# A change to a kernel

A Trainium2 kernel in raw Bass. Each change is traced through the code before it is run; then its result is given, and at the end why.

## The inputs

From the reference program:

~~~python
kernel_name = 'mk_prb_d2_jaxref_r8_7fa0b8'
~~~

The reference program's inputs, by name, type and shape:

~~~text
L0_attn_x: float32 [8, 512, 128]
L0_attn_Wk: float32 [128, 128]
L0_attn_Wq: float32 [128, 128]
L0_attn_Wv: float32 [128, 128]
L0_attn_Wo: float32 [128, 128]
L0_attn_bo: float32 [128]
L0_attn_kln_w: float32 [8]
L0_attn_kln_b: float32 [8]
L0_attn_qln_w: float32 [8]
L0_attn_qln_b: float32 [8]
L0_ffn_norm_gamma: float32 [128]
L0_ffn_slot_norm_gamma: float32 [128]
L0_ffn_slot_embeds: float32 [8, 64, 128]
L0_ffn_w1: float32 [8, 128, 512]
L0_ffn_b1: float32 [8, 512]
L0_ffn_w2: float32 [8, 512, 128]
L0_ffn_b2: float32 [8, 128]
L1_attn_w_q12: float32 [128, 256]
L1_attn_w_k12: float32 [128, 256]
L1_attn_w_v: float32 [128, 128]
L1_attn_lambda_q1: float32 [128]
L1_attn_lambda_k1: float32 [128]
L1_attn_lambda_q2: float32 [128]
L1_attn_lambda_k2: float32 [128]
L1_ffn_ln1_weight: float32 [128]
L1_ffn_ln1_bias: float32 [128]
L1_ffn_ln2_weight: float32 [128]
L1_ffn_ln2_bias: float32 [128]
L1_ffn_qkv_weight: float32 [256, 128]
L1_ffn_proj_weight: float32 [128, 128]
L1_ffn_router_weight: float32 [128, 8]
L1_ffn_moe_w1: float32 [8, 128, 512]
L1_ffn_moe_w2: float32 [8, 512, 128]
~~~

## The kernel

This version passes the check below. Parts that the changes do not touch are left out, as marked.

~~~python
from contextlib import ExitStack
import concourse.bass as bass
from concourse import mybir
ALU = mybir.AluOpType
ACT = mybir.ActivationFunctionType
# ... lines 6 to 11 stand in the diff
NT = T // P
TILES = B * NT
H, HD = 16, 8
ES, EXP, SLOTS = 512, 8, 64
HID = 512
NJ = HID // P
EPS = 1e-5
NEG = -1.0e30
KV, S1 = 8, 8
CAP = 1280
class Chain:
    def __init__(self, eng, sem):
        self.eng, self.sem, self.start, self.n, self.it, self.per = eng, sem, 0, 0, 0, 0
    def loop(self, it, per):
        self.start, self.n, self.it, self.per = self.start + self.n, 0, it, per
    def end_loop(self, times):
        assert self.n == self.per, (self.n, self.per)
        self.start, self.n, self.it, self.per = self.start + times * self.per, 0, 0, 0
    def link(self, ins):
        self.n += 1
        ins.then_inc(self.sem, 1)
        self.eng.wait_ge(self.sem, self.it * self.per + (self.start + self.n))
def at(half, par, per, n):
    return half * (2 * per) + (par * per + n)
G = 4
NG = H // G
SL = 32
class Rounds:
    def __init__(self, times, ahead, period, length, streams):
        items, self.early, self.period = [], set(), period
        for time, item in times:
            if time < ahead:
                time += length
                self.early.add(item)
            items.append((time, item))
        self.order = [item for _, item in sorted(items)]
        self.streams = {name: [x for x in self.order if belongs(x)] for name, belongs in streams.items()}
    def passed(self, stream, it, ahead, kind, g, i):
        item = (kind, g % self.period, i)
        names = self.streams[stream]
        back = ahead + g // self.period - (item in self.early)
        return it * len(names) + ((2 + back) * len(names) + names.index(item) + 1)
    def place_before(self, stream, item, step, first):
        names = self.streams[stream]
        n = names.index(item)
        if first:
            earlier = [x for x in names[n % step:n:step] if x in self.early]
            return (earlier[-1], False) if earlier else (None, False)
        if n >= step:
            return names[n - step], False
        return names[-1 - (len(names) - 1 - n) % step], True
    def value(self, stream, it, item, earlier):
        names = self.streams[stream]
        return it * len(names) + ((1 if earlier else 2) * len(names) + names.index(item) + 1)
class Skip:
    def __init__(self, rounds, eng, sem, stream, times=1):
        self.eng, self.sem, self.names, self.times = eng, sem, rounds.streams[stream], times
        self.early = rounds.early
        self.past(-len(self.names))
    def past(self, given):
        n = given
        while n < len(self.names) and (n < 0 or self.names[n] not in self.early):
            n += 1
        if n > given:
            if given > 0:
                self.eng.wait_ge(self.sem, self.times * (len(self.names) + given))
            self.eng.sem_inc(self.sem, self.times * (n - given))
    def after(self, item):
        self.past(self.names.index(item) + 1)
# ... lines 81 to 96 left out
B_ROUNDS = Rounds(item_times(), AHEAD, PG, 8 * PG, {
# ... lines 98 to 107 left out
def d_item_times():
    for b in range(2):
# ... lines 110 to 124 left out
        yield t0 + 4.8, ("ge", b, 0)
        yield t0 + 6.3, ("gs", b, 0)
        yield t0 + 9.3, ("gf", b, 0)
        yield t0 + 10.85, ("o", b, 0)
# ... lines 129 to 134 stand in the diff
          ln1w_in, ln1b_in, ln2w_in, ln2b_in, wqkv1_in, wproj_in, wr_in, mw1_in, mw2_in, out):
    ctx = ExitStack()
    with ctx:
        def sb(name, shape, dt=F32, at=None):
            return (at or ctx).enter_context(nc.sbuf_tensor(name, shape, dt))
        def sem(name):
            return ctx.enter_context(nc.semaphore(name))
        pair01 = [ctx.enter_context(nc.psum_tensor(f"banks{i}", [P, 2, 512], F32)) for i in range(4)]
        bank = [pair01[i // 2][:, i % 2, :] for i in range(8)]
        banks2 = [pair01[i][:] for i in range(3)]
        x = sb("x", [P, TILES, D])
        ident = sb("ident", [P, P])
        st = sb("st", [P, TILES, 2])
        sd = sb("sd", [P, TILES])
        rstd = sb("rstd", [P, TILES])
        bn6 = sb("bn6", [P, 8, 6])
# ... lines 151 to 153 left out
        turns = sem("turns")
# ... lines 155 to 160 left out
        s_out = sem("out_written")
# ... lines 162 to 248 left out
        Dm = lambda name, shape, dt=F32, at=memD: sb("D_" + name, shape, dt, at=at)
        y = Dm("y", [P, TILES + 2 * NT, D])
        ao = Dm("ao", [P, TILES, D])
# ... lines 252 to 257 stand in the diff
        wqkv1, wqk, wv = D1("wqkv1", [P, 2 * D]), D1("wqk", [P, 4 * D]), D1("wv", [P, D])
        lam = D1("lam", [P, 4, D])
        lms = D1("lms", [P, 6])
        rst2, var2 = D1("rst2", [P, TILES]), D1("var2", [P, TILES])
        ys, ly = D1("ys", [P, 2, NT, D]), D1("ly", [P, 2, NT, D])
        yT, lyT = D1("yT", [P, 2, T]), D1("lyT", [P, 2, T])
        qk = D1("qk", [P, 2, 4, T])
        vt = D1("vt", [P, 2, NT, D])
# ... lines 266 to 285 stand in the diff
        D_wf, D_oe = sem("D_weighed"), sem("D_outputs_out")
        D_ps, D_sr = sem("D_products"), sem("D_scores_summed")
        D_sub, D_se, D_pv, D_gr = sem("D_shifted"), sem("D_group_exp"), sem("D_value_products"), sem("D_group_done")
        D_rms, D_mxg = sem("D_rms"), sem("D_group_max")
        D_sq, D_end = sem("D_mean_squares"), sem("D_over")
        memD1.close()
# ... lines 292 to 322 stand in the diff
            for c in range(4):
                sp.dma_start(x[:, 8 * c:8 * c + 8, :], x_in[8 * c * P:(8 * c + 8) * P, :].rearrange(
# ... lines 325 to 334 left out
            def expert_weights(pr, par):
                sp.dma_start(w1[:, par, :], w1_in[bass.ds(pr * (2 * P) + par * P, P), :]).then_inc(C_w[par], 16)
# ... lines 337 to 361 left out
            def spread_keys(it, first):
                skips = [Skip(B_ROUNDS, sp, B_kp[g], f"K{g}", 64) for g in range(NG)] if first else None
# ... lines 364 to 381 left out
            for dst, src in ((ln1w, ln1w_in), (ln1b, ln1b_in), (ln2w, ln2w_in), (ln2b, ln2b_in)):
                sp.dma_start(dst[:], src.partition_broadcast(P)).then_inc(D_in, 16)
            sp.dma_start(wproj[:], wproj_in).then_inc(D_in, 16)
            sp.dma_start(wr[:], wr_in).then_inc(D_in, 16)
            sp.dma_start(wqkv1[:], wqkv1_in).then_inc(D_in, 16)
            sp.dma_start(wqk[:, 0:2 * D], wq12_in).then_inc(D_in, 16)
            sp.dma_start(wqk[:, 2 * D:4 * D], wk12_in).then_inc(D_in, 16)
# ... lines 389 to 405 stand in the diff
            own = Chain(pool, pool_own)
            g.memset(eps[:], EPS).then_inc(s_const, 1)
            own.link(g.memset(ident[:], 0.0))
            g.affine_select(out=ident[:], in_=ident[:], compare_op=ALU.not_equal, fill=1.0, base=0,
                            pattern=[[-1, P]], channel_multiplier=1).then_inc(s_const, 1)
            pool.wait_ge(C_os, TILES + 4)
# ... lines 412 to 414 left out
            own.link(g.affine_select(out=mask_q[:], in_=mask_q[:], compare_op=ALU.is_ge, fill=NEG, base=0,
                                     pattern=[[-1, P]], channel_multiplier=1))
            own.link(g.affine_select(out=mask_k[:], in_=mask_k[:], compare_op=ALU.is_ge, fill=NEG, base=0,
                                     pattern=[[1, P]], channel_multiplier=-1))
# ... lines 419 to 431 left out
            with pool.Fori(0, B // 2) as hb:
                own.loop(hb, 2 * 8)
                for par in range(2):
                    i0 = hb * (2 * NT) + par * NT
                    g_last = NG * par + NG - 1 - PG
                    for n, padded, ready in ((1, ks, B_ks), (0, qs, B_qs)):
                        pool.wait_ge(B_mf, B_ROUNDS.passed("misc", hb, False, "KZ"[1 - n], g_last, 0))
                        pool.sem_inc(turns, 1)
                        src = qkv[:, bass.ds(i0, NT), n * D:(n + 1) * D].rearrange("p t (h c) -> p t h c", c=HD)
# ... lines 441 to 455 left out
                        g.tensor_tensor(low, flat, dst[:, :, 0:HD].bitcast(F32), ALU.subtract).then_inc(ready, 1)
                        pool.wait_ge(ready, hb * 2 + (par + 1))
                    pool.wait_ge(B_pv, B_ROUNDS.passed("pv", hb, False, "pv", g_last, NT - 1))
                    pool.sem_inc(turns, 1)
# ... lines 460 to 464 left out
                    xb = x[:, bass.ds(i0, NT), :]
                    g.tensor_tensor(xb, xb, bo[:].unsqueeze(1).broadcast_to([P, NT, D]), ALU.add).then_inc(B_bo, 1)
            own.end_loop(B // 2)
            for ready in (B_ks, B_qs, B_v):
                pool.wait_ge(ready, B)
                pool.sem_inc(ready, 2)
# ... lines 471 to 476 stand in the diff
            g.memset(y[:, TILES:TILES + 2 * NT, :], 0.0).then_inc(D_wq, 1)
# ... lines 478 to 481 left out
            with pool.Fori(0, NT) as j:
                for par in range(2):
# ... lines 484 to 486 left out
                    for n, s_ in enumerate(SEEN[par]):
# ... lines 488 to 491 left out
                        pool.sem_inc(turns, 1)
# ... lines 493 to 501 left out
                    for n, s_ in enumerate(SEEN[par]):
# ... lines 503 to 505 left out
                        pool.sem_inc(turns, 1)
# ... lines 507 to 513 left out
            own.link(g.memset(tri[:], 1.0))
            own.link(g.memset(ones[:], 1.0))
            own.link(g.affine_select(out=tri[:], in_=tri[:], compare_op=ALU.is_gt, fill=0.0, base=0,
# ... lines 517 to 533 stand in the diff
            own = Chain(dve, dve_own)
            dve.wait_ge(s_w, 16 * 3)
            w8 = wqkv[:, 0:2 * D].rearrange("p (h c) -> p h c", c=HD)
            own.link(v.tensor_reduce(wsum[:], w8, X, ALU.add))
            own.link(v.tensor_scalar(wsum[:], wsum[:], -1.0 / HD, None, ALU.mult))
            v.tensor_tensor(w8, w8, wsum[:].unsqueeze(2).broadcast_to([P, 2 * H, HD]), ALU.add).then_inc(A_wc, 1)
# ... lines 540 to 547 left out
            v.tensor_copy(sd[:], st[:, :, 1]).then_inc(s_var, 1)
# ... lines 549 to 740 left out
            def dve_round_d(it, first):
                skips = {"s": Skip(D_ROUNDS, dve, D_mx, "s"), "c": Skip(D_ROUNDS, dve, D_df, "c"),
                         "o": Skip(D_ROUNDS, dve, D_oe, "o")} if first else None
                for item in D_ROUNDS.order:
# ... lines 745 to 789 left out
                    elif kind == "gv":
# ... lines 791 to 793 left out
                        v.tensor_reduce(gun[:, n, :], prodv[:, off:off + (s_ + 1) * P].rearrange("p (t c) -> p c t", c=P),
                                        X, ALU.add).then_inc(D_gr, 1)
# ... lines 796 to 805 left out
            with dve.Fori(0, B // 2) as it:
                own.loop(it, 2 * (NT * 2 + 3 + 1 + 2 + 1))
                dve_round_d(it, False)
            own.end_loop(B // 2)
            v.tensor_scalar(oms[:], oms[:], 1.0 / D, None, ALU.mult).then_inc(D_sq, 1)
# ... lines 811 to 903 stand in the diff
            own = Chain(act, act_own)
# ... lines 905 to 908 left out
            with act.Fori(0, B) as b:
                for t in range(NT + 1):
                    if t < NT:
                        act.wait_ge(A_xTp, b * NT + (t + 1))
                        act.wait_ge(A_qp, b * NT + (t + 1))
                        a.copy(xTA[:, t % 2, :], bank[t % 2][:, 0:P]).then_inc(A_xTs, 1)
# ... lines 915 to 930 left out
            with act.Fori(0, B // 2) as hb:
                for par in range(2):
                    def turned(k):
                        act.wait_ge(C_tp, at(hb, par, 9, k + 1) + 9)
                        src = bank[(9 * par + k) % 2][:]
# ... lines 936 to 1033 left out
            def act_round_d(it, first):
                skips = {"y": Skip(D_ROUNDS, act, D_ys, "y"), "misc": Skip(D_ROUNDS, act, D_me, "misc"),
                         "s": Skip(D_ROUNDS, act, D_ex, "s"), "T": Skip(D_ROUNDS, act, D_te, "T")} if first else None
                for item in D_ROUNDS.order:
# ... lines 1038 to 1043 left out
                    if kind == "y":
                        wait(D_mf, "misc", "Y", b - 2, 0)
                        i0 = (it + (item in D_ROUNDS.early)) * (2 * NT) + b * NT
# ... lines 1047 to 1057 left out
                    elif kind == "T":
                        wait(D_tf, "T", "T", b, n)
                        wait(D_wf, "w", "w", b - (n < 2), (n - 2) % NT)
                        a.copy(dfT[:, n % 2, :], bank[1][:]).then_inc(D_te, 1)
                    elif kind == "ge":
                        act.wait_ge(D_sub, at(it, b, 1, 1))
                        a.activation(sc[:], sc[:], ACT.Exp, scale=float(HD) ** -0.5).then_inc(D_se, 1)
# ... lines 1065 to 1071 left out
            a.activation(oms[:], oms[:], ACT.Sqrt, bias=eps[:, 0:1]).then_inc(D_rms, 1)
            with act.Fori(0, B // 2) as hb:
                for par in range(2):
                    act.wait_ge(F_aof, at(hb, par, 1, 1) + 2)
# ... lines 1076 to 1096 stand in the diff
            pe.wait_ge(s_const, 2)
            pe.wait_ge(A_wc, 1)
            pe.sem_inc(A_xTs, 2)
            pe.sem_inc(A_qs, 2)
            with pe.Fori(0, B) as b:
                for t in range(NT + 1):
                    if t < NT:
                        pe.wait_ge(A_xn, b * NT + (t + 1))
                        pe.wait_ge(A_xTs, b * NT + (t + 1))
                        t_.transpose(bank[t % 2][:, 0:P], xnA[:, t, :], ident[:]).then_inc(A_xTp, 1)
# ... lines 1107 to 1122 left out
            with pe.Fori(0, B // 2) as hb:
                for par in range(2):
                    def turn(k, blocks):
# ... lines 1126 to 1373 left out
            pe.wait_ge(F_const, 1)
            pe.sem_inc(F_ha, 2)
            pe.sem_inc(F_at, 2)
            with pe.Fori(0, B // 2) as hb:
                for par in range(2):
                    pe.wait_ge(F_ao, at(hb, par, 1, 1))
# ... lines 1380 to 1385 left out
                    for t in range(NT):
                        ins = t_.matmul(bank[2 + par][:, t * P:(t + 1) * P], aoT[:, par, t * P:(t + 1) * P], wproj[:],
# ... lines 1388 to 1437 stand in the diff
    c = np.ascontiguousarray
# ... lines 1439 to 1473 left out
~~~

## The check

Each version is built for the chip and then run in the instruction-level simulator with its race detector on. The run must end, and the outputs must be finite and agree with the reference within bounds. A version can fail by a data race, a semaphore race, a deadlock, NaN or inf, wrong values, a read of memory that it has not written, or a refusal by the build. The simulator fills memory that was never written with NaN and refuses most reads of bytes that still belong to an earlier tile. The race detector takes semaphore waits and drains, with what follows from them, as order. Queue order serves between TensorE's matmuls and transposes, except in the row-tile case below; on another engine it does not order a compute instruction's write after an earlier compute instruction's read, whatever the distance. It also counts as data races, when nothing orders them, two engines on one PSUM bank and 32-partition quadrant, reads included; two matmuls from different row tiles of one tiling mode into one bank and quadrant; and two Pool instructions in which different Q7 cores both read or both write the same 16 partitions, the cores being counted from each operand's start partition. A wait on an engine's compute instruction covers its earlier compute instructions. Most reads of SBUF or PSUM bytes last written under another tensor's name are refused, padding included.

## Change 1, to the kernel above

~~~diff
--- before.py
+++ after.py
@@ -6,6 +6,7 @@
 F32 = mybir.dt.float32
 F32R = mybir.dt.float32r
 BF16 = mybir.dt.bfloat16
+I32 = mybir.dt.int32
 X = mybir.AxisListType.X
 P = 128
 B, T, D = 8, 512, 128
@@ -129,6 +130,15 @@
 D_ROUNDS = Rounds(d_item_times(), 2.9, 2, 16, {
     "y": lambda x: x[0] == "y", "misc": lambda x: x[0] in "YPV", "s": lambda x: x[0] == "s",
     "c": lambda x: x[0] == "c", "T": lambda x: x[0] == "T", "w": lambda x: x[0] == "w", "o": lambda x: x[0] == "o"})
+def g_item_times():
+    for e in range(2):
+        for c, (turn, hidden, output) in enumerate(((-2.5, 0, 2), (-1.5, 1, 4), (-0.8, 3, 5))):
+            yield 6 * e + turn, ("t", e, c)
+            yield 6 * e + hidden, ("h", e, c)
+            yield 6 * e + output, ("y", e, c)
+G_ROUNDS = Rounds(g_item_times(), 0, 2, 12, {
+    "t": lambda x: x[0] == "t", "h": lambda x: x[0] == "h", "y": lambda x: x[0] == "y"})
+FQ = 4
 SEEN = ((0, 3, 4, 7), (1, 2, 5, 6))
 def build(nc, x_in, wqkv_in, wo_in, bo_in, qlnw_in, qlnb_in, klnw_in, klnb_in, gam_in, sgam_in, slots_in,
           w1_in, b1_in, w2_in, b2_in, wq12_in, wk12_in, wv_in, lams_in,
@@ -252,6 +262,8 @@
         ln1w, ln1b = Dm("ln1w", [P, D]), Dm("ln1b", [P, D])
         ln2w, ln2b = Dm("ln2w", [P, D]), Dm("ln2b", [P, D])
         wproj, wr = Dm("wproj", [P, D]), Dm("wr", [P, EXP])
+        od = Dm("od", [P, TILES, D])
+        drs = Dm("drs", [P, TILES])
         memD1 = ctx.enter_context(ExitStack())
         D1 = lambda name, shape, dt=F32: Dm(name, shape, dt, memD1)
         q1 = D1("q1", [P, TILES, 2 * D])
@@ -266,20 +278,19 @@
         pr_ = D1("pr", [P, 4, T])
         dmx, dsum = D1("dmx", [P, 4]), D1("dsum", [P, 4])
         dco = D1("dco", [P, 2, 2])
-        drs = D1("drs", [P, TILES])
         dfT = D1("dfT", [P, 2, T])
         prod = D1("prod", [P, 18 * P])
         oms = D1("oms", [P, TILES])
+        zeros = D1("zeros", [P, D])
         prq = D1("prq", [P, NT, D])
         prodv = D1("prodv", [P, 18 * P])
         sc = D1("sc", [P, 4, S1, H])
         smx, ssum = D1("smx", [P, 4, H]), D1("ssum", [P, 4, H])
         gun = D1("gun", [P, 4, D])
-        od = D1("od", [P, TILES, D])
         D_in, D_var, D_sd, D_lam, D_le = sem("D_in"), sem("D_var"), sem("D_sd"), sem("D_lam_sums"), sem("D_lam_exp")
         D_ly, D_lp, D_lt = sem("D_ly_ready"), sem("D_ly_turned"), sem("D_lyT_in_sbuf")
         D_gp, D_gq, D_wq = sem("D_q1_in_psum"), sem("D_q1_in_sbuf"), sem("D_wq_scaled")
-        D_ys = sem("D_y_placed")
+        D_ys, D_z = sem("D_y_placed"), sem("D_rows_cleared")
         D_mf, D_me = sem("D_misc_full"), sem("D_misc_empty")
         D_sf, D_mx, D_ex = sem("D_scores"), sem("D_max"), sem("D_exp")
         D_df, D_tf, D_te = sem("D_difference"), sem("D_difference_turned"), sem("D_difference_in_sbuf")
@@ -292,31 +303,50 @@
         memF = ctx.enter_context(ExitStack())
         Fm = lambda name, shape, dt=F32: sb("F_" + name, shape, dt, at=memF)
         ha = Fm("ha", [P, TILES, D])
-        xfT = Fm("xfT", [P, B * T])
         aos = Fm("aos", [P, 2, NT, D])
         aoT = Fm("aoT", [P, 2, T])
-        xs = Fm("xs", [P, 2, NT, D])
+        xs = Fm("xs", [P, FQ, NT, D])
         xfs = Fm("xfs", [P, 2, T])
-        t1 = Fm("t1", [P, 2, D])
+        t1 = Fm("t1", [P, NT, D])
         mv = Fm("mv", [P, NT, 2])
-        rl, ra, rb, oh1, oh2 = (Fm(n, [P, TILES, EXP]) for n in ("rl", "ra", "rb", "oh1", "oh2"))
-        desc, gate = Fm("desc", [P, EXP]), Fm("gate", [P, TILES, EXP])
-        r1, r2, r3, r4 = (Fm(n, [P, TILES]) for n in ("r1", "r2", "r3", "r4"))
+        rl, ra, rb, oh1, oh2 = (Fm(n, [P, FQ, NT, EXP]) for n in ("rl", "ra", "rb", "oh1", "oh2"))
+        r3 = Fm("r3", [P, FQ, NT])
+        before_ = Fm("before", [P, NT + 1, EXP])
+        pos, away = Fm("pos", [P, FQ, NT, EXP]), Fm("away", [P, FQ, NT, EXP])
+        desc, first_row = Fm("desc", [P, EXP]), Fm("first_row", [P, EXP])
+        top1, top2 = Fm("top1", [P, TILES]), Fm("top2", [P, TILES])
+        share, e2 = Fm("share", [P, 2, TILES]), Fm("e2", [P, TILES])
+        row = Fm("row", [P, 2, TILES])
+        rowi = Fm("rowi", [P, FQ, 2, NT], I32)
+        rowg, kept = Fm("rowg", [P, 2, TILES], I32), Fm("kept", [P, 2, TILES])
         tri, ones = Fm("tri", [P, P]), Fm("ones", [P, P])
-        tot, inc, res = (Fm(n, [P, EXP, TILES]) for n in ("tot", "inc", "res"))
         F_ao, F_aof = sem("F_ao_staged"), sem("F_ao_turned")
         F_at, F_pj, F_ha = sem("F_aoT_in_sbuf"), sem("F_projected"), sem("F_ha_ready")
+        F_od = sem("F_od_scaled")
         F_var, F_sd = sem("F_var"), sem("F_sd")
         F_xs, F_xp, F_xf = sem("F_xs_ready"), sem("F_xs_turned"), sem("F_xfT_ready")
-        F_rp, F_rs, F_cp = sem("F_router_psum"), sem("F_router_sbuf"), sem("F_xfT_copied")
-        F_d, F_e, F_mk, F_pre, F_g = sem("F_gap"), sem("F_gap_exp"), sem("F_mask"), sem("F_prefix"), sem("F_gates")
+        F_rp, F_mk, F_pre, F_row = sem("F_router_psum"), sem("F_mask"), sem("F_prefix"), sem("F_rows_ready")
+        F_sc, F_free = [sem(f"F_scattered{q}") for q in range(FQ)], sem("F_xs_free")
+        F_d, F_e, F_g = sem("F_gap"), sem("F_gap_exp"), sem("F_gates")
         F_const = sem("F_constants")
+        CT = CAP // P
+        CHUNKS = ((0, 4), (4, 4), (8, 2))
         gw1, gw2 = Fm("gw1", [P, 2, HID]), Fm("gw2", [P, 2, NJ, D])
+        xe, xeT = Fm("xe", [P, 2, CT, D]), Fm("xeT", [P, 2, CAP])
         gh = Fm("gh", [P, 2, NJ, T])
-        G_w = [sem("G_w_even"), sem("G_w_odd")]
-        G_hp, G_hs, G_yp, G_ys = sem("G_hidden_psum"), sem("G_hidden_sbuf"), sem("G_y_psum"), sem("G_y_added")
+        yo = Fm("yo", [P, 2, CT, D])
+        G_w, G_x = [sem("G_w_even"), sem("G_w_odd")], [sem("G_rows_even"), sem("G_rows_odd")]
+        G_tp, G_ts = sem("G_rows_turned"), sem("G_rowsT_in_sbuf")
+        G_hp, G_hs, G_yp, G_ys = sem("G_hidden_psum"), sem("G_hidden_sbuf"), sem("G_y_psum"), sem("G_y_sbuf")
+        G_yd = [sem("G_y_stored_even"), sem("G_y_stored_odd")]
+        fetch = Fm("fetch", [P, 2, 2, NT], I32)
+        back = Fm("back", [P, 2, 2, NT, D])
+        G_bk, G_bu = [sem("G_back_even"), sem("G_back_odd")], sem("G_back_used")
+        G_xr = sem("G_x_ready")
         memF.close()
         memD.close()
+        rows_dram = nc.dram_tensor("rows_dram", (EXP * CAP, D), F32, kind="Internal").ap()
+        y_dram = nc.dram_tensor("y_dram", (EXP * CAP, D), F32, kind="Internal").ap()
         block = ctx.enter_context(nc.Block())
         @block.sync
         def _(sp):
@@ -389,17 +419,49 @@
             sp.dma_start(wv[:], wv_in).then_inc(D_in, 16)
             for n in range(4):
                 sp.dma_start(lam[:, n, :], lams_in[n, :].partition_broadcast(P)).then_inc(D_in, 16)
+            sp.wait_ge(D_z, 1)
+            for e in range(EXP):
+                sp.dma_start(rows_dram[e * CAP:(e + 1) * CAP, :].rearrange("(p n) d -> p n d", p=P),
+                             zeros[:].unsqueeze(1).broadcast_to([P, CAP // P, D])).then_inc(D_z, 16)
             sp.wait_ge(D_rms, 2)
-            sp.sem_inc(G_yp, 2 * B * NT)
-            with sp.Fori(0, EXP // 2) as pr:
-                for par in range(2):
-                    sp.wait_ge(G_yp, at(pr, par, B * NT, B * NT))
-                    sp.dma_start(gw1[:, par, :], mw1_in[bass.ds(pr * (2 * P) + par * P, P), :]).then_inc(G_w[par], 16)
-                    sp.dma_start(gw2[:, par, :, :], mw2_in[bass.ds(pr * (2 * HID) + par * HID, HID), :].rearrange(
-                        "(j p) d -> p j d", p=P)).then_inc(G_w[par], 16)
-            sp.wait_ge(G_ys, EXP * TILES + 4)
-            sp.dma_start(out.rearrange("(i p) d -> p i d", p=P), x[:]).then_inc(s_out, 16)
-            sp.wait_ge(s_out, 16)
+            def load_weights(pr, par):
+                sp.dma_start(gw1[:, par, :], mw1_in[bass.ds(pr * (2 * P) + par * P, P), :]).then_inc(G_w[par], 16)
+                sp.dma_start(gw2[:, par, :, :], mw2_in[bass.ds(pr * (2 * HID) + par * HID, HID), :].rearrange(
+                    "(j p) d -> p j d", p=P)).then_inc(G_w[par], 16)
+            def load_rows(pr, par):
+                sp.dma_start(xe[:, par, :, :], rows_dram[bass.ds(pr * (2 * CAP) + par * CAP, CAP), :].rearrange(
+                    "(n p) d -> p n d", p=P)).then_inc(G_x[par], 16)
+            def store_y(pr, par):
+                sp.wait_ge(G_ys, G_ROUNDS.passed("y", pr, False, "y", par, 2))
+                sp.dma_start(y_dram[bass.ds(pr * (2 * CAP) + par * CAP, CAP), :].rearrange("(n p) d -> p n d", p=P),
+                             yo[:, par, :, :]).then_inc(G_yd[par], 16)
+            for par in range(2):
+                load_weights(0, par)
+            sp.sem_inc(F_free, FQ)
+            with sp.Fori(0, B // FQ) as hq:
+                for q in range(FQ):
+                    sp.wait_ge(F_sc[q], hq * (16 * 2 * NT) + 16 * 2 * NT)
+                    sp.sem_inc(F_free, 1)
+            for par in range(2):
+                load_rows(0, par)
+            for par in range(2):
+                sp.sem_inc(G_yd[par], 16)
+            with sp.Fori(1, EXP // 2) as pr:
+                for par in range(2):
+                    sp.wait_ge(G_tp, G_ROUNDS.passed("t", pr - 1, False, "t", par, 2))
+                    load_rows(pr, par)
+                    store_y(pr - 1, par)
+                    sp.wait_ge(G_yp, G_ROUNDS.passed("y", pr - 1, False, "y", par, 2))
+                    load_weights(pr, par)
+            sp.wait_ge(G_x[0], 16 * (EXP // 2))
+            sp.sem_inc(G_x[0], 16)
+            for par in range(2):
+                store_y(EXP // 2 - 1, par)
+            with sp.Fori(0, B) as b:
+                sp.wait_ge(G_xr, b + 1)
+                sp.dma_start(out[bass.ds(b * T, T), :].rearrange("(i p) d -> p i d", p=P),
+                             x[:, bass.ds(b * NT, NT), :]).then_inc(s_out, 16)
+            sp.wait_ge(s_out, 16 * B)
         @block.gpsimd
         def _(pool):
             g = nc.gpsimd
@@ -471,6 +533,8 @@
             pool.sem_inc(B_end, 1)
             pool.wait_ge(B_end, 5)
             pool.wait_ge(D_sd, 1)
+            g.memset(zeros[:], 0.0).then_inc(D_z, 1)
+            pool.wait_ge(D_sd, 1)
             own.link(g.memset(sc[:], NEG))
             pool.wait_ge(D_in, 16 * 14)
             g.tensor_scalar(wqk[:, 0:2 * D], wqk[:, 0:2 * D], DSCALE, 0.0, ALU.mult, ALU.add).then_inc(D_wq, 1)
@@ -517,17 +581,47 @@
                                      pattern=[[1, P]], channel_multiplier=-1))
             g.iota(desc[:], pattern=[[-1, EXP]], base=EXP, channel_multiplier=0,
                    allow_small_or_imprecise_dtypes=True).then_inc(F_const, 1)
+            g.iota(first_row[:], pattern=[[CAP, EXP]], base=0, channel_multiplier=0,
+                   allow_small_or_imprecise_dtypes=True).then_inc(F_const, 1)
             pool.sem_inc(F_aof, 2)
             with pool.Fori(0, B // 2) as hb:
                 for par in range(2):
+                    i0 = hb * (2 * NT) + par * NT
                     pool.wait_ge(F_aof, at(hb, par, 1, 1))
                     pool.sem_inc(turns, 1)
-                    g.tensor_copy(aos[:, par], ao[:, bass.ds(hb * (2 * NT) + par * NT, NT), :]).then_inc(F_ao, 1)
+                    g.tensor_copy(aos[:, par], ao[:, bass.ds(i0, NT), :]).then_inc(F_ao, 1)
+                    g.tensor_tensor(od[:, bass.ds(i0, NT), :], od[:, bass.ds(i0, NT), :],
+                                    drs[:, bass.ds(i0, NT)].unsqueeze(2).broadcast_to([P, NT, D]), ALU.mult
+                                    ).then_inc(F_od, 1)
+            pool.wait_ge(D_z, 16 * EXP + 1)
+            with pool.Fori(0, B // FQ) as hq:
+                for q in range(FQ):
+                    pool.wait_ge(F_row, hq * FQ + (q + 3))
+                    pool.sem_inc(turns, 1)
+                    for t in range(NT):
+                        for k in range(2):
+                            pool.indirect_dma_start(
+                                out=rows_dram[:, :], out_offset=bass.IndirectOffsetOnAxis(ap=rowi[:, q, k, t:t + 1], axis=0),
+                                in_=xs[:, q, t, :], in_offset=None, bounds_check=EXP * CAP - 1, oob_is_err=False
+                            ).then_inc(F_sc[q], 16)
+            pool.wait_ge(F_g, 1)
+            for par in range(2):
+                pool.wait_ge(G_yd[par], 16 * (EXP // 2 + 1))
+            pool.sem_inc(G_bu, 2)
             with pool.Fori(0, B // 2) as hb:
-                for par in range(2):
-                    pool.wait_ge(F_xf, at(hb, par, 1, 1) + 2)
+                own.loop(hb, 2)
+                for par in range(2):
+                    pool.wait_ge(G_bu, at(hb, par, 1, 1))
                     pool.sem_inc(turns, 1)
-                    g.tensor_copy(xfT[:, bass.ds(hb * (2 * T) + par * T, T)], xfs[:, par, :]).then_inc(F_cp, 1)
+                    own.link(g.tensor_copy(fetch[:, par], rowg[:, :, bass.ds(hb * (2 * NT) + par * NT, NT)]))
+                    pool.sem_inc(turns, 1)
+                    for k in range(2):
+                        for t in range(NT):
+                            pool.indirect_dma_start(
+                                out=back[:, par, k, t, :], out_offset=None, in_=y_dram[:, :],
+                                in_offset=bass.IndirectOffsetOnAxis(ap=fetch[:, par, k, t:t + 1], axis=0),
+                                bounds_check=EXP * CAP - 1, oob_is_err=False).then_inc(G_bk[par], 16)
+            own.end_loop(B // 2)
         @block.vector
         def _(dve):
             v = nc.vector
@@ -811,93 +905,144 @@
             dve.wait_ge(D_rms, 1)
             own.link(v.reciprocal(drs[:], oms[:]))
             own.link(v.tensor_scalar(drs[:], drs[:], 1.0 - LAMBDA_INIT, None, ALU.mult))
-            with dve.Fori(0, TILES) as i:
-                xi = x[:, bass.ds(i, 1), :].squeeze(1)
-                v.scalar_tensor_tensor(out=xi, in0=od[:, bass.ds(i, 1), :].squeeze(1), scalar=drs[:, bass.ds(i, 1)],
-                                       in1=xi, op0=ALU.mult, op1=ALU.add)
-            own.link(v.tensor_copy(var2[:], oms[:]))
             dve.sem_inc(D_rms, 1)
             with dve.Fori(0, B // 2) as hb:
-                own.loop(hb, 2 * 4)
+                own.loop(hb, 2 * 5)
                 for par in range(2):
                     i0 = hb * (2 * NT) + par * NT
+                    xb, hab = x[:, bass.ds(i0, NT), :], ha[:, bass.ds(i0, NT), :]
                     dve.wait_ge(F_pj, at(hb, par, 1, 1))
-                    own.link(v.tensor_tensor(ha[:, bass.ds(i0, NT), :], bank[2 + par][:].rearrange("p (t d) -> p t d", d=D),
+                    own.link(v.tensor_tensor(hab, bank[2 + par][:].rearrange("p (t d) -> p t d", d=D),
                                              y[:, bass.ds(i0, NT), :], ALU.add))
                     dve.sem_inc(F_ha, 1)
-                    v.tensor_tensor(x[:, bass.ds(i0, NT), :], x[:, bass.ds(i0, NT), :], ha[:, bass.ds(i0, NT), :], ALU.add)
                     for t in range(NT):
-                        last = v.bn_stats(bn6[:, t, :], ha[:, bass.ds(i0 + t, 1), :].squeeze(1))
-                    own.link(last)
+                        ins = v.bn_stats(bn6[:, t, :], ha[:, bass.ds(i0 + t, 1), :].squeeze(1))
+                    own.link(ins)
+                    own.link(v.tensor_tensor(xb, xb, hab, ALU.add))
                     dve.sem_inc(turns, 1)
                     for t in range(NT):
-                        last = v.bn_aggr(mv[:, t, :], bn6[:, t, :])
-                    own.link(last)
+                        ins = v.bn_aggr(mv[:, t, :], bn6[:, t, :])
+                    own.link(ins)
                     own.link(v.tensor_copy(st[:, bass.ds(i0, NT), :], mv[:]))
+                    dve.wait_ge(F_od, at(hb, par, 1, 1))
+                    v.tensor_tensor(xb, xb, od[:, bass.ds(i0, NT), :], ALU.add)
             own.end_loop(B // 2)
             v.tensor_copy(sd[:], st[:, :, 1]).then_inc(F_var, 1)
             dve.wait_ge(F_sd, 1)
             own.link(v.reciprocal(rstd[:], sd[:]))
-            dve.sem_inc(F_xp, 2)
+            own.link(v.memset(before_[:, NT, :], 0.0))
+            dve.sem_inc(F_xp, FQ)
+            dve.wait_ge(F_const, 2)
+            with dve.Fori(0, B // FQ) as hq:
+                own.loop(hq, FQ * (1 + 13 + NT + 5 + 4))
+                for step in range(FQ + 2):
+                    if step < FQ:
+                        q = step
+                        dve.wait_ge(F_free, hq * FQ + (q + 1))
+                        dve.wait_ge(F_xp, hq * FQ + (q + 1))
+                        if q == 1:
+                            dve.wait_ge(F_xs, hq * FQ + 1)
+                        i0 = hq * (FQ * NT) + q * NT
+                        for t in range(NT):
+                            ins = v.scalar_tensor_tensor(out=t1[:, t, :], in0=ha[:, bass.ds(i0 + t, 1), :].squeeze(1),
+                                                         scalar=st[:, bass.ds(i0 + t, 1), 0], in1=ln2w[:],
+                                                         op0=ALU.subtract, op1=ALU.mult)
+                        own.link(ins)
+                        for t in range(NT):
+                            ins = v.scalar_tensor_tensor(out=xs[:, q, t, :], in0=t1[:, t, :],
+                                                         scalar=rstd[:, bass.ds(i0 + t, 1)], in1=ln2b[:],
+                                                         op0=ALU.mult, op1=ALU.add)
+                        ins.then_inc(F_xs, 1)
+                    if 1 <= step <= FQ:
+                        q = step - 1
+                        i0 = hq * (FQ * NT) + q * NT
+                        def wide(small):
+                            return small.unsqueeze(2).broadcast_to([P, NT, EXP])
+                        def best(src, top, one_hot):
+                            own.link(v.tensor_reduce(top, src, X, ALU.max))
+                            own.link(v.tensor_tensor(ra[:, q], src, wide(top), ALU.is_equal))
+                            own.link(v.tensor_tensor(ra[:, q], ra[:, q], desc[:].unsqueeze(1).broadcast_to([P, NT, EXP]),
+                                                     ALU.mult))
+                            own.link(v.tensor_reduce(r3[:, q], ra[:, q], X, ALU.max))
+                            own.link(v.tensor_tensor(one_hot, ra[:, q], wide(r3[:, q]), ALU.is_equal))
+                        dve.wait_ge(F_rp, hq * FQ + (q + 3))
+                        own.link(v.tensor_copy(rl[:, q], bank[6 + q % 2][:, 0:NT * EXP].rearrange("p (t e) -> p t e", e=EXP)))
+                        best(rl[:, q], top1[:, bass.ds(i0, NT)], oh1[:, q])
+                        own.link(v.scalar_tensor_tensor(out=rb[:, q], in0=oh1[:, q], scalar=NEG, in1=rl[:, q],
+                                                        op0=ALU.mult, op1=ALU.add))
+                        best(rb[:, q], top2[:, bass.ds(i0, NT)], oh2[:, q])
+                        own.link(v.tensor_tensor(ra[:, q], oh1[:, q], oh2[:, q], ALU.add))
+                        dve.sem_inc(F_mk, 1)
+                    if step >= 2:
+                        q = step - 2
+                        i0 = hq * (FQ * NT) + q * NT
+                        dve.wait_ge(F_pre, hq * FQ + (q + 1))
+                        counts = bank[q % 2][:, NT * EXP:2 * NT * EXP].rearrange("p (t e) -> p t e", e=EXP)
+                        own.link(v.tensor_copy(before_[:, 0, :], before_[:, NT, :]))
+                        for t in range(NT):
+                            own.link(v.tensor_tensor(before_[:, t + 1, :], before_[:, t, :], counts[:, t, :], ALU.add))
+                        own.link(v.tensor_tensor(pos[:, q], before_[:, 0:NT, :],
+                                                 bank[q % 2][:, 0:NT * EXP].rearrange("p (t e) -> p t e", e=EXP), ALU.add))
+                        own.link(v.tensor_scalar(away[:, q], pos[:, q], float(CAP), float(EXP * CAP), ALU.is_ge, ALU.mult))
+                        own.link(v.tensor_tensor(pos[:, q], pos[:, q], away[:, q], ALU.add))
+                        own.link(v.tensor_tensor(pos[:, q], pos[:, q], first_row[:].unsqueeze(1)
+                                                 .broadcast_to([P, NT, EXP]), ALU.add))
+                        for k, one_hot in enumerate((oh1, oh2)):
+                            own.link(v.tensor_tensor(one_hot[:, q], one_hot[:, q], pos[:, q], ALU.mult))
+                            own.link(v.tensor_reduce(row[:, k, bass.ds(i0, NT)], one_hot[:, q], X, ALU.add))
+                        dve.sem_inc(turns, 1)
+                        for k in range(2):
+                            ins = v.tensor_copy(rowi[:, q, k, :], row[:, k, bass.ds(i0, NT)])
+                        ins.then_inc(F_row, 1)
+            own.end_loop(B // FQ)
+            v.tensor_tensor(e2[:], top2[:], top1[:], ALU.subtract).then_inc(F_d, 1)
+            own.link(v.tensor_scalar(kept[:], row[:], float(EXP * CAP), None, ALU.is_lt))
+            own.link(v.tensor_scalar(row[:], row[:], float(EXP * CAP - 1), None, ALU.min))
+            own.link(v.tensor_copy(rowg[:], row[:]))
+            dve.wait_ge(F_e, 1)
+            own.link(v.tensor_scalar(share[:, 0], e2[:], 1.0, None, ALU.add))
+            own.link(v.reciprocal(share[:, 0], share[:, 0]))
+            own.link(v.tensor_tensor(share[:, 1], e2[:], share[:, 0], ALU.mult))
+            own.link(v.tensor_tensor(share[:], share[:], kept[:], ALU.mult))
+            dve.sem_inc(F_g, 1)
+            def dve_round_g(it, first):
+                skips = {"t": Skip(G_ROUNDS, dve, G_ts, "t"), "y": Skip(G_ROUNDS, dve, G_ys, "y")} if first else None
+                for item in G_ROUNDS.order:
+                    kind, e, c = item
+                    if kind == "h" or (first and item not in G_ROUNDS.early):
+                        continue
+                    ahead = item in G_ROUNDS.early
+                    n0, n = CHUNKS[c]
+                    if kind == "t":
+                        dve.wait_ge(G_tp, G_ROUNDS.passed("t", it, ahead, "t", e, c))
+                        dve.wait_ge(G_hp, NJ * G_ROUNDS.passed("h", it, ahead, "h", e - 2, c))
+                        v.tensor_copy(xeT[:, e, n0 * P:(n0 + n) * P], bank[6 + (3 * e + c) % 2][:, 0:n * P]
+                                      ).then_inc(G_ts, 1)
+                    else:
+                        dve.wait_ge(G_yp, G_ROUNDS.passed("y", it, ahead, "y", e, c))
+                        if c == 0:
+                            dve.wait_ge(G_yd[e], it * 16 + 16)
+                        v.tensor_copy(yo[:, e, n0:n0 + n, :], bank[4 + (3 * e + c) % 2][:, 0:n * D].rearrange(
+                            "p (n d) -> p n d", d=D)).then_inc(G_ys, 1)
+                    if first:
+                        skips[kind].after(item)
+            dve_round_g(-1, True)
+            with dve.Fori(0, EXP // 2) as it:
+                dve_round_g(it, False)
             with dve.Fori(0, B // 2) as hb:
-                own.loop(hb, 2 * NT)
-                for par in range(2):
-                    dve.wait_ge(F_xp, at(hb, par, 1, 1))
-                    for t in range(NT):
-                        i = hb * (2 * NT) + (par * NT + t)
-                        own.link(v.scalar_tensor_tensor(out=t1[:, t % 2, :], in0=ha[:, bass.ds(i, 1), :].squeeze(1),
-                                                        scalar=st[:, bass.ds(i, 1), 0], in1=ln2w[:],
-                                                        op0=ALU.subtract, op1=ALU.mult))
-                        v.scalar_tensor_tensor(out=xs[:, par, t, :], in0=t1[:, t % 2, :], scalar=rstd[:, bass.ds(i, 1)],
-                                               in1=ln2b[:], op0=ALU.mult, op1=ALU.add).then_inc(F_xs, 1)
-                    dve.wait_ge(F_rp, at(hb, par, 1, 1))
-                    v.tensor_copy(rl[:, bass.ds(hb * (2 * NT) + par * NT, NT), :],
-                                  bank[6 + par][:, 0:NT * EXP].rearrange("p (t e) -> p t e", e=EXP)).then_inc(F_rs, 1)
+                own.loop(hb, 2 * 2)
+                for par in range(2):
+                    dve.wait_ge(G_bk[par], hb * (16 * 2 * NT) + 16 * 2 * NT)
+                    for k in range(2):
+                        for t in range(NT):
+                            i = hb * (2 * NT) + (par * NT + t)
+                            xi = x[:, bass.ds(i, 1), :].squeeze(1)
+                            ins = v.scalar_tensor_tensor(out=xi, in0=back[:, par, k, t, :], scalar=share[:, k, bass.ds(i, 1)],
+                                                         in1=xi, op0=ALU.mult, op1=ALU.add)
+                        own.link(ins)
+                    dve.sem_inc(G_bu, 1)
+                    dve.sem_inc(G_xr, 1)
             own.end_loop(B // 2)
-            dve.wait_ge(F_rs, B + 2)
-            dve.wait_ge(F_const, 1)
-            def wide(small):
-                return small[:].unsqueeze(2).broadcast_to([P, TILES, EXP])
-            def best(src, top, one_hot):
-                own.link(v.tensor_reduce(top[:], src[:], X, ALU.max))
-                own.link(v.tensor_tensor(ra[:], src[:], wide(top), ALU.is_equal))
-                own.link(v.tensor_tensor(ra[:], ra[:], desc[:].unsqueeze(1).broadcast_to([P, TILES, EXP]), ALU.mult))
-                own.link(v.tensor_reduce(r3[:], ra[:], X, ALU.max))
-                own.link(v.tensor_tensor(one_hot[:], ra[:], wide(r3), ALU.is_equal))
-            best(rl, r1, oh1)
-            own.link(v.scalar_tensor_tensor(out=rb[:], in0=oh1[:], scalar=NEG, in1=rl[:], op0=ALU.mult, op1=ALU.add))
-            best(rb, r2, oh2)
-            v.tensor_tensor(r4[:], r2[:], r1[:], ALU.subtract).then_inc(F_d, 1)
-            own.link(v.tensor_tensor(ra[:], oh1[:], oh2[:], ALU.add))
-            dve.sem_inc(F_mk, 1)
-            dve.wait_ge(F_e, 1)
-            own.link(v.tensor_scalar(r1[:], r4[:], 1.0, None, ALU.add))
-            own.link(v.reciprocal(r1[:], r1[:]))
-            own.link(v.tensor_tensor(r2[:], r4[:], r1[:], ALU.mult))
-            own.link(v.tensor_tensor(oh1[:], oh1[:], wide(r1), ALU.mult))
-            own.link(v.tensor_tensor(oh2[:], oh2[:], wide(r2), ALU.mult))
-            own.link(v.tensor_tensor(rb[:], oh1[:], oh2[:], ALU.add))
-            dve.wait_ge(F_pre, 1)
-            own.link(v.tensor_copy(tot[:], bank[1][:, 0:TILES * EXP].rearrange("p (i e) -> p e i", e=EXP)))
-            own.link(v.memset(res[:], 1.0))
-            own.link(v.memset(res[:, :, 0:1], 0.0))
-            own.link(v.tensor_tensor_scan(inc[:].rearrange("p e i -> p (e i)"), res[:].rearrange("p e i -> p (e i)"),
-                                          tot[:].rearrange("p e i -> p (e i)"), 0.0, ALU.mult, ALU.add))
-            own.link(v.tensor_tensor(inc[:], inc[:], tot[:], ALU.subtract))
-            own.link(v.tensor_tensor(gate[:], bank[0][:, 0:TILES * EXP].rearrange("p (i e) -> p i e", e=EXP),
-                                     inc[:].rearrange("p e i -> p i e"), ALU.add))
-            own.link(v.tensor_scalar(gate[:], gate[:], float(CAP), None, ALU.is_lt))
-            own.link(v.tensor_tensor(gate[:], gate[:], rb[:], ALU.mult))
-            dve.sem_inc(F_g, 1)
-            with dve.Fori(0, EXP) as e:
-                with dve.Fori(0, B) as c:
-                    for t in range(NT):
-                        i = c * NT + t
-                        xi = x[:, bass.ds(i, 1), :].squeeze(1)
-                        dve.wait_ge(G_yp, e * (B * NT) + c * NT + (t + 1) + 2 * B * NT)
-                        v.scalar_tensor_tensor(out=xi, in0=bank[4 + t][:, 0:D],
-                                               scalar=gate[:, bass.ds(i, 1), bass.ds(e, 1)].squeeze(1), in1=xi,
-                                               op0=ALU.mult, op1=ALU.add).then_inc(G_ys, 1)
         @block.scalar
         def _(act):
             a = nc.scalar
@@ -1076,21 +1221,30 @@
                     a.copy(aoT[:, par, :], bank[par][:]).then_inc(F_at, 1)
             act.wait_ge(F_var, 1)
             a.activation(sd[:], sd[:], ACT.Sqrt, bias=eps[:, 0:1]).then_inc(F_sd, 1)
-            act.sem_inc(F_cp, 2)
-            with act.Fori(0, B // 2) as hb:
-                for par in range(2):
-                    act.wait_ge(F_xp, at(hb, par, 1, 1) + 2)
-                    act.wait_ge(F_cp, at(hb, par, 1, 1))
-                    a.copy(xfs[:, par, :], bank[4 + par][:]).then_inc(F_xf, 1)
+            act.sem_inc(F_rp, 2)
+            with act.Fori(0, B // FQ) as hq:
+                for q in range(FQ):
+                    act.wait_ge(F_xp, hq * FQ + (q + 1 + FQ))
+                    act.wait_ge(F_rp, hq * FQ + (q + 1))
+                    a.copy(xfs[:, q % 2, :], bank[4 + q % 2][:]).then_inc(F_xf, 1)
             act.wait_ge(F_d, 1)
-            a.activation(r4[:], r4[:], ACT.Exp).then_inc(F_e, 1)
-            with act.Fori(0, EXP) as e:
-                with act.Fori(0, B // 2) as hc:
-                    for par in range(2):
-                        act.wait_ge(G_yp, e * (B * NT) + at(hc, par, NT, 0) + (2 * B * NT - NT))
-                        for n in range(NJ):
-                            act.wait_ge(G_hp, e * (B * NJ) + at(hc, par, NJ, n + 1))
-                            a.activation(gh[:, par, n, :], bank[n][:], ACT.Gelu).then_inc(G_hs, 1)
+            a.activation(e2[:], e2[:], ACT.Exp).then_inc(F_e, 1)
+            def act_round_g(it, first):
+                if first:
+                    Skip(G_ROUNDS, act, G_hs, "h", NJ)
+                    return
+                for item in G_ROUNDS.order:
+                    kind, e, c = item
+                    if kind != "h":
+                        continue
+                    n = CHUNKS[c][1] * P
+                    act.wait_ge(G_yp, G_ROUNDS.passed("y", it, False, "y", (3 * e + c - 2) // 3, (c - 2) % 3))
+                    for m in range(NJ):
+                        act.wait_ge(G_hp, NJ * G_ROUNDS.passed("h", it, False, "h", e, c) - (NJ - 1 - m))
+                        a.activation(gh[:, (3 * e + c) % 2, m, 0:n], bank[m][:, 0:n], ACT.Gelu).then_inc(G_hs, 1)
+            act_round_g(-1, True)
+            with act.Fori(0, EXP // 2) as it:
+                act_round_g(it, False)
         @block.tensor
         def _(pe):
             t_ = nc.tensor
@@ -1388,50 +1542,76 @@
                                         start=True, stop=True)
                     ins.then_inc(F_pj, 1)
             pe.sem_inc(F_xf, 2)
-            pe.sem_inc(F_rs, 2)
-            with pe.Fori(0, B // 2) as hb:
-                for par in range(2):
-                    pe.wait_ge(F_xs, at(hb, par, NT, NT))
-                    pe.wait_ge(F_xf, at(hb, par, 1, 1))
-                    for t in range(NT):
-                        ins = t_.transpose(bank[4 + par][:, t * P:(t + 1) * P], xs[:, par, t, :], ident[:])
-                    ins.then_inc(F_xp, 1)
-                    pe.wait_ge(F_xf, at(hb, par, 1, 1) + 2)
-                    pe.wait_ge(F_rs, at(hb, par, 1, 1))
-                    for t in range(NT):
-                        ins = t_.matmul(bank[6 + par][:, t * EXP:(t + 1) * EXP], xfs[:, par, t * P:(t + 1) * P], wr[:],
-                                        start=True, stop=True)
-                    ins.then_inc(F_rp, 1)
-            pe.wait_ge(F_mk, 1)
-            mask = ra[:].rearrange("p i e -> p (i e)")
-            t_.matmul(bank[0][:, 0:TILES * EXP], tri[:], mask, start=True, stop=True)
-            t_.matmul(bank[1][:, 0:TILES * EXP], ones[:], mask, start=True, stop=True).then_inc(F_pre, 1)
-            pe.wait_ge(F_cp, B + 2)
-            pe.sem_inc(G_hs, 4)
-            pe.sem_inc(G_ys, 4)
-            pe.wait_ge(F_g, 1)
-            with pe.Fori(0, EXP // 2) as pr:
-                for ep in range(2):
-                    pe.wait_ge(G_w[ep], pr * 32 + 32)
-                    pe.sem_inc(turns, 1)
-                    with pe.Fori(0, B // 2) as hc:
-                        for par in range(2):
-                            eb = pr * (2 * B) + ep * B
-                            def hidden():
-                                for n in range(NJ):
-                                    pe.wait_ge(G_hs, eb * NJ + at(hc, par, NJ, n + 1))
-                                    t_.matmul(bank[n][:], gw1[:, ep, n * P:(n + 1) * P],
-                                              xfT[:, bass.ds(hc * (2 * T) + par * T, T)], start=True, stop=True
-                                              ).then_inc(G_hp, 1)
-                            hidden()
-                            for t in range(NT):
-                                pe.wait_ge(G_ys, eb * NT + at(hc, par, NT, t + 1))
-                                for n in range(NJ):
-                                    if t == 0:
-                                        pe.wait_ge(G_hs, eb * NJ + at(hc, par, NJ, n + 1) + 4)
-                                    ins = t_.matmul(bank[4 + t][:, 0:D], gh[:, par, n, t * P:(t + 1) * P],
-                                                    gw2[:, ep, n, :], start=(n == 0), stop=(n == NJ - 1))
-                                ins.then_inc(G_yp, 1)
+            pe.sem_inc(F_mk, 2)
+            pe.sem_inc(F_row, 2)
+            with pe.Fori(0, B // FQ) as hq:
+                for step in range(FQ + 1):
+                    if step < FQ:
+                        q = step
+                        pe.wait_ge(F_xs, hq * FQ + (q + 1))
+                        pe.wait_ge(F_xf, hq * FQ + (q + 1))
+                        for t in range(NT):
+                            ins = t_.transpose(bank[4 + q % 2][:, t * P:(t + 1) * P], xs[:, q, t, :], ident[:])
+                        ins.then_inc(F_xp, 1)
+                    if step:
+                        q = step - 1
+                        pe.wait_ge(F_mk, hq * FQ + (q + 3))
+                        pe.wait_ge(F_row, hq * FQ + (q + 1))
+                        mask = ra[:, q].rearrange("p t e -> p (t e)")
+                        t_.matmul(bank[q % 2][:, 0:NT * EXP], tri[:], mask, start=True, stop=True)
+                        t_.matmul(bank[q % 2][:, NT * EXP:2 * NT * EXP], ones[:], mask, start=True, stop=True
+                                  ).then_inc(F_pre, 1)
+                    if step < FQ:
+                        q = step
+                        pe.wait_ge(F_xf, hq * FQ + (q + 3))
+                        pe.wait_ge(F_mk, hq * FQ + (q + 1))
+                        for t in range(NT):
+                            ins = t_.matmul(bank[6 + q % 2][:, t * EXP:(t + 1) * EXP], xfs[:, q % 2, t * P:(t + 1) * P], wr[:],
+                                            start=True, stop=True)
+                        ins.then_inc(F_rp, 1)
+            def pe_round_g(it, first):
+                if first:
+                    Skip(G_ROUNDS, pe, G_hp, "h", NJ)
+                    Skip(G_ROUNDS, pe, G_yp, "y")
+                    skip = Skip(G_ROUNDS, pe, G_tp, "t")
+                for item in G_ROUNDS.order:
+                    kind, e, c = item
+                    ahead = item in G_ROUNDS.early
+                    if first and not ahead:
+                        continue
+                    n0, n = CHUNKS[c]
+                    alt = (3 * e + c) % 2
+                    if kind == "t":
+                        if c == 0:
+                            pe.wait_ge(G_x[e], it * 16 + 16 * (1 + ahead))
+                        before, earlier = G_ROUNDS.place_before("t", item, 2, first)
+                        if before:
+                            pe.wait_ge(G_ts, G_ROUNDS.value("t", it, before, earlier))
+                        for m in range(n):
+                            ins = t_.transpose(bank[6 + alt][:, m * P:(m + 1) * P], xe[:, e, n0 + m, :], ident[:])
+                        ins.then_inc(G_tp, 1)
+                        if first:
+                            skip.after(item)
+                    elif kind == "h":
+                        if c == 0:
+                            pe.wait_ge(G_w[e], it * 32 + 32)
+                        pe.wait_ge(G_ts, G_ROUNDS.passed("t", it, False, "t", e, c))
+                        e1, c1 = (3 * e + c - 1) // 3, (c - 1) % 3
+                        for m in range(NJ):
+                            pe.wait_ge(G_hs, NJ * G_ROUNDS.passed("h", it, False, "h", e1, c1) - (NJ - 1 - m))
+                            t_.matmul(bank[m][:, 0:n * P], gw1[:, e, m * P:(m + 1) * P], xeT[:, e, n0 * P:(n0 + n) * P],
+                                      start=True, stop=True).then_inc(G_hp, 1)
+                    else:
+                        pe.wait_ge(G_ys, G_ROUNDS.passed("y", it, False, "y", (3 * e + c - 2) // 3, (c - 2) % 3))
+                        pe.wait_ge(G_hs, NJ * G_ROUNDS.passed("h", it, False, "h", e, c))
+                        for t in range(n):
+                            for m in range(NJ):
+                                ins = t_.matmul(bank[4 + alt][:, t * D:(t + 1) * D], gh[:, alt, m, t * P:(t + 1) * P],
+                                                gw2[:, e, m, :], start=(m == 0), stop=(m == NJ - 1))
+                        ins.then_inc(G_yp, 1)
+            pe_round_g(-1, True)
+            with pe.Fori(0, EXP // 2) as it:
+                pe_round_g(it, False)
 def host_args(i):
     import numpy as np
     a = {k: np.asarray(v) for k, v in i.items()}
~~~

### Trace

1. The diff, in order.
 - Globals: adds I32, `G_ROUNDS` (streams t, h, y) and `FQ = 4`.
 - D memory: `od` and `drs` move from D1 to the longer-lived D memory. `zeros` and semaphore `D_z` are new.
 - F memory: drops `xfT`, `gate`, `tot/inc/res`. Adds row indices, `xe`, `xeT`, `yo`, `fetch`, `back`, two internal DRAM tensors and their semaphores.
 - SP: clears `rows_dram`, loads weights and rows, stores y, writes the output per batch.
 - Pool: memset of `zeros`, second iota, `od*drs`, scatters, gathers.
 - DVE: the `x` additions, routing in quarters, the `G` round, the combine.
 - ACT and PE: the matching router and expert rounds (banks 0-7).

2. Space. D1 loses 16384+128 bytes, D gains the same, and `zeros` adds 512. F adds up to 108928 bytes: `ha` 16384, `aos` and `aoT` to 24576, `xs` to 32768, `xfs` and small tiles to 45376, `gw1`/`gw2` to 53568, `xe` 63808, `xeT` 74048, `gh` 90432, `yo` 100672, `fetch`+`back` 108928. The new D1 is about 113664. D1 still sets the peak of the D memory, which grows by 512 bytes.

3. Does F overwrite live D1 bytes? `zeros` lies at about 97280 of D1, inside `yo` (90432 to 100672). It is read by the clearing DMAs until `D_z` is 129. Pool waits `16 * EXP + 1` before any scatter, SP waits all `F_sc` before `load_rows`, and `yo` is written only from those rows. Closed. `gw1`/`gw2` (45376 to 53568) cover the end of `ly`, `yT`, and `lyT`. SP loads them after `D_rms >= 2`, one increment by ACT's Sqrt after its D rounds, one by DVE after its links; ACT evacuates the misc products made from `yT`, run-over ones included.

4. `zeros`: Pool's memset raises `D_z` to 1, SP waits 1, then eight DMAs add 16 each, 129 in all. The memset stands after the `D_sd` wait that also guards `sc`.

5. Does Pool's `od*drs` follow DVE's writes? DVE links both `drs` writes, then `dve.sem_inc(D_rms, 1)`. Pool's entry wait for the F phase is in lines 507-513, left out. Pool overwrites D1 bytes there with `tri`, so some wait on the D phase stands among them; which one is not visible. The product raises `F_od`; DVE waits hb*2+par+1 before adding into `x`. DVE links in that loop: ha, bn_stats, x, bn_aggr, copy = 5 per par, matching `2 * 5`.

6. Routing counts. Links per quarter: 1 for t1; 1+5+1+5+1 = 13; copy, four sums, pos, away, two pos = NT+5; 4 for rows. That equals the declared figure. `t1` reuse: q=1 waits `F_xs` for quarter 0; later quarters follow links issued after the previous xs writes. `before_[:, NT]` is zeroed and linked first.

7. Waits for quarter k. ACT adds 2 to `F_rp` and needs k+1, so router k-2 has finished with `xfs[k%2]`. PE adds 2 to `F_mk`: mask k needs k+3, router bank 6+k%2 needs k+1 (rl k-2 read). PE adds 2 to `F_row`: the prefix bank k%2 needs k+1; Pool needs k+3. Each preset precedes the other engine's first increment through `F_xp`/`F_xf`/`F_rp`.
 PE trips: transpose 0, router 0; transpose 1, mask 0, router 1; ... step 4 does mask 3 only. Mask 2 needs `F_row` 3, given at DVE step 2; mask 3 needs 4, given at step 3. DVE step 5 needs `F_pre` 4, from PE step 4. In the second trip, xs 0 needs `F_free` 5: scatters of quarter 0 finished at `F_sc[0]` = 8*16 = 128. No cycle.

8. Scatter. `rowi` is int32, exact for values up to about 20000. Rows beyond capacity get +10240 and so fail `bounds_check`; kept rows are distinct per expert through the exclusive prefix plus `before_`. The writes of unordered scatters are therefore disjoint. If the detector counted the whole `rows_dram[:, :]` per DMA this would be a race; the Trainium skill does not say how it counts. All rows are cleared, hence never NaN.

9. `G_ROUNDS`. Sorted: h00, h01, y00, h02, t10, y01, t11, y02, t12, h10, h11, y10, h12, t00, y11, t01, y12, t02; only t0* are early. Skip presets: t 9, h 48, y 12. In the first round t00 reaches 6+3+1 = 10 and t02 12. In trip 0, h00 waits `G_ts` 10, t10 gives 13, the next t00 16. The names agree with `passed`.
 t banks alternate 7,6,7,6,7,6; t10's predecessor is t01 of the earlier trip (value 11), the same bank. `xeT` reuse: t00 ahead in trip 0 waits `G_hp` 52, which is h00. h banks: `G_hs` 45..48 first, all preset. `gh` slot: ACT h02 waits y00, which PE issues before h02; h12 waits y10, likewise. y banks alternate and wait the y two back. Each y group finishes its four matmuls before the next `start`, so cleared bits in the bank harm nothing; the PSUM page of the Trainium skill says `first_mm` clears bits, not data.

10. SP against PE. Trip 0 of PE needs `G_x[0]` 32 for the early t00. SP issues `load_rows(1,0)` after `G_tp` 12, already met. Then `store_y(0,0)`, `G_yp` 15 and the weights. t10 in trip 1 needs `G_x[1]` 32, issued after `G_tp` 15. The last trip's early t00 needs 80: loads give 64, and `sp.sem_inc(G_x[0], 16)` supplies the rest before the final stores. `G_yd` preset 16 frees `yo` in trip 0; trip 1 needs 32, after the first store. Pool's 80 is preset plus four stores. No cycle.

11. Combine. `rowg` is clamped to 10239, `kept` zeroes the share, and `y_dram` is wholly stored. Pool presets `G_bu` by 2 and links `fetch` before eight gathers; DVE waits 128 per trip, links each k's four updates, then increments `G_bu` and `G_xr`. Links 2*2 agree. SP stores batch b at `G_xr` b+1; the final wait 128 covers eight DMAs. `F_const` 2 covers `first_row`; `F_g` covers `rowg`.

12. Weighing. No step reached a certain fault. Operands are legal: one PSUM input per DVE op, no Pool operand in PSUM. The riskiest access is the expert pipeline's early t00 with its extra `G_x` count, closed by `sp.sem_inc(G_x[0], 16)`. The residual doubts are Pool's left-out entry wait before `drs` and the scatters' handling, either of which would show as a data race. The forecast is a pass.

Verdict before the run: it passes the check (chance of passing: 75 in 100).

### Result

The version passed the check.

## Why change 1 passed

A near version failed with a data race:

~~~text
RaceCondition: Single-core race (core 0)
WRITE(F_t1) without proper synchronization with prior op READ(F_t1) which is DVE instruction #1467, but this WRITE is only synchronized with DVE instructions through #1466.
Prior Instruction I-3493 : DVE TensorScalarPtr out=[dt.float32@F_xs_set:[[2048, 128], [1, 128]]] in=[dt.float32@F_t1_set:[[512, 128], [1, 128]], dt.float32@rstd_set:R[DVE_tmp_3496][[32, 128], [1, 1]], dt.float32@D_ln2b_set:[[128, 128], [1, 128]]] op0=AluOpType.mult reverse0=False op1=AluOpType.add reverse1=False apply_transpose=False is_tensor_scalar_addr=False is_scalar_tensor_tensor=True is_tensor_tensor_scan=False negate_second_output=False 
[cut]
~~~

From that version to this one:

~~~diff
--- before.py
+++ after.py
@@ -327,5 +327,5 @@
         F_xs, F_xp, F_xf = sem("F_xs_ready"), sem("F_xs_turned"), sem("F_xfT_ready")
         F_rp, F_mk, F_pre, F_row = sem("F_router_psum"), sem("F_mask"), sem("F_prefix"), sem("F_rows_ready")
-        F_sc = [sem(f"F_scattered{q}") for q in range(FQ)]
+        F_sc, F_free = [sem(f"F_scattered{q}") for q in range(FQ)], sem("F_xs_free")
         F_d, F_e, F_g = sem("F_gap"), sem("F_gap_exp"), sem("F_gates")
         F_const = sem("F_constants")
@@ -438,6 +438,9 @@
             for par in range(2):
                 load_weights(0, par)
-            for q in range(FQ):
-                sp.wait_ge(F_sc[q], 16 * 2 * NT * (B // FQ + 1))
+            sp.sem_inc(F_free, FQ)
+            with sp.Fori(0, B // FQ) as hq:
+                for q in range(FQ):
+                    sp.wait_ge(F_sc[q], hq * (16 * 2 * NT) + 16 * 2 * NT)
+                    sp.sem_inc(F_free, 1)
             for par in range(2):
                 load_rows(0, par)
@@ -592,6 +595,4 @@
                                     ).then_inc(F_od, 1)
             pool.wait_ge(D_z, 16 * EXP + 1)
-            for q in range(FQ):
-                pool.sem_inc(F_sc[q], 16 * 2 * NT)
             with pool.Fori(0, B // FQ) as hq:
                 for q in range(FQ):
@@ -938,6 +939,8 @@
                     if step < FQ:
                         q = step
-                        dve.wait_ge(F_sc[q], 16 * 2 * NT * hq + 16 * 2 * NT)
+                        dve.wait_ge(F_free, hq * FQ + (q + 1))
                         dve.wait_ge(F_xp, hq * FQ + (q + 1))
+                        if q == 1:
+                            dve.wait_ge(F_xs, hq * FQ + 1)
                         i0 = hq * (FQ * NT) + q * NT
                         for t in range(NT):
@@ -988,4 +991,5 @@
                             own.link(v.tensor_tensor(one_hot[:, q], one_hot[:, q], pos[:, q], ALU.mult))
                             own.link(v.tensor_reduce(row[:, k, bass.ds(i0, NT)], one_hot[:, q], X, ALU.add))
+                        dve.sem_inc(turns, 1)
                         for k in range(2):
                             ins = v.tensor_copy(rowi[:, q, k, :], row[:, k, bass.ds(i0, NT)])
~~~

The tight spot is `t1`, now one tile of NT rows that every quarter rewrites. In step 0 DVE links the quarter-0 `t1` writes, then four `xs` instructions read `t1` with only `ins.then_inc(F_xs, 1)` behind them. Step 1 writes `t1` for quarter 1 before any further `own.link`.

`if q == 1: dve.wait_ge(F_xs, hq * FQ + 1)` closes it: only DVE raises `F_xs`, once per quarter, on the last `xs` instruction, and a wait on a compute instruction covers the engine's earlier compute instructions. Quarters 2 and 3 come after the routing links of the step before. The next trip's quarter 0 comes after the links of steps 4 and 5.

The near version lacks that wait. Its message names a DVE read of `F_t1` writing `F_xs`, instruction #1467, with order only through #1466. That fits the `t1` link being the last order point; the writer is cut, and is likely quarter 1's `t1` write. Its `F_xp` wait gives no cover: the preset is 4, so quarter 1 needs 2 in the first trip, already met, and 6 in the second, which reaches only first-trip transposes.

The deciding rule is the check's, borne out by the message: on DVE, queue order does not put a write after an earlier read.

On a chip. No chip run of this version is shown, and a pass in the simulator leaves that open.

The trace in hindsight. Step 6 decided it: "q=1 waits `F_xs` for quarter 0; later quarters follow links" is the closing argument, and its link counts (1, 13, NT+5, 4) recount correctly. The last step names the early t00 as riskiest instead, but its closing line is sound.

Step 8 has a loose number: "values up to about 20000". An overflowing row can reach 4095 + 10240 + 8960 = 23295; this is still exact in fp32 and still out of bounds, so nothing changes.

Step 5 rests on Pool's left-out lines. The pass settles, for the simulator, its entry-wait doubt and step 8's doubt about counting whole scatters as races.

To carry over. When a scratch tile becomes shared by successive rounds on DVE, find for each rewrite a wait or an explicit drain before it that covers the last read of the previous round. Check each round separately, since the first rewrite may precede any link.
